# A change to a kernel

A Trainium2 kernel in raw Bass. Each change is traced through the code before it is run; then its result is given, and at the end why.

## The inputs

From the reference program:

~~~python
kernel_name = 'mk_conv_preact_d1_conv_nhwc32_7d4a07'
~~~

The reference program's inputs, by name, type and shape:

~~~text
x: float32 [128, 224, 32, 32]
L0_conv_Wq: float32 [224, 224]
L0_conv_Wk: float32 [224, 224]
L0_conv_Wv: float32 [224, 224]
L0_conv_Wo: float32 [224, 224]
L0_conv_bo: float32 [224]
L0_conv_pos_emb: float32 [1, 1, 8, 16, 16]
L0_conv_scale: float32 [1]
~~~

## The kernel

This version passes the check below. Parts that the changes do not touch are left out, as marked.

~~~python
from contextlib import ExitStack
import concourse.bass as bass
from concourse import mybir
from concourse.alu_op_type import AluOpType as ALU
ACT = mybir.ActivationFunctionType
AX = mybir.AxisListType
F32 = mybir.dt.float32
I32 = mybir.dt.int32
F16 = mybir.dt.float16
B, C, HH, WW = 128, 224, 32, 32
WS = 8
NW = HH // WS
TOK = HH * WW
CH, CP = 2, C // 2
HEADS = 8
D = C // HEADS
DP = 32
HG = 2
HPG = HEADS // HG
WIN = NW * NW
PAIRS = 4
TILE = 128
T2 = 2
STEPS = B * TOK // (T2 * TILE)
HALVES = STEPS // 2
HTOK = TOK // 2
HROWS = WS // 2
G = 16
GROUP_N = C * HH * (WW // G)
EPS = 1e-5
MASK = -1e30
X_SCALE = 16.0
W_BITS = 12
PASSES = ((0, 0), (0, 1), (1, 0))
UNIT = T2 * HG * HPG
XBUFS = 6
QBUFS = 3
VBUFS = 8
LOAD_LEAD, SUM_LEAD, RSQ_LEAD, TOT_LEAD, STAT_LEAD = 15, 14, 13, 12, 11
NORM_LEAD, SPLIT_LEAD, PROJ_LEAD = 9, 5, 4
PV_LAG, OUT_LAG, FINAL_LAG, STORE_LAG = 2, 3, 4, 7
PERIOD = 4 * XBUFS
FIRST = -LOAD_LEAD
LOOP_AT = 12
ROUNDS = (STEPS - LOAD_LEAD - LOOP_AT) // PERIOD
LOOP_END = LOOP_AT + ROUNDS * PERIOD
LAST = STEPS + STORE_LAG - 3
def build(nc, x, wq, wk, wv, wo, bo, pos, scale, out):
    ctx = ExitStack()
    with ctx:
        def sb(name, shape, dt=F32):
            return ctx.enter_context(nc.sbuf_tensor(name, shape, dt))
        def ps(name, shape):
            return ctx.enter_context(nc.psum_tensor(name, shape, F32))
        def sem(name):
            return ctx.enter_context(nc.semaphore(name))
# ... lines 57 to 59 left out
        both = sb("both", [CP, 2, 2 * G])
        st = sb("st", [CP, 2 * G])
        var = sb("var", [CP, G])
        half_var = sb("half_var", [CP, G])
# ... lines 64 to 79 left out
        sc = sb("sc", [128, 2, UNIT * 32])
        mx = sb("mx", [128, 2, UNIT])
        sm = sb("sm", [128, 2, UNIT])
        rs = sb("rs", [128, 2, UNIT])
        pt_f = sb("pt_f", [128, 2, UNIT * 32])
        p_bd = sb("p_bd", [128, 2, PAIRS, UNIT * 32])
        ohi = sb("ohi", [128, 2, T2 * HG, WIN, WS], F16)
        olo = sb("olo", [128, 2, T2 * HG, WIN, WS], F16)
        wqk = sb("wqk", [CP, 2, CH, 2 * 256], F16)
# ... lines 89 to 101 left out
        s_scale = sb("s_scale", [128, 1])
        pos_sb = sb("pos_sb", [128, 2, T2, HG, 2, 2, WIN])
        pos_in = sc[:, 0, 0:HEADS * 32].rearrange("p (h c n) -> p h c n", c=2, n=WIN)
        ones = sb("ones", [128, 128])
        ps_qk = (ps("ps_q", [128, HTOK]), ps("ps_k", [128, HTOK]))
        ps_v = ps("ps_v", [128, T2, 256])
        ps_out = ps("ps_out", [128, 512])
        ps_s = ps("ps_s", [128, 2, 512])
        ps_o = ps("ps_o", [128, UNIT * 32])
        ps_tot = ps("ps_tot", [128, 2 * G])
        x_loaded = [[sem(f"x_loaded{ch}_{s}") for s in range(XBUFS)] for ch in range(CH)]
        y_stored = [[sem(f"y_stored{ch}_{s}") for s in range(XBUFS)] for ch in range(CH)]
        weights_loaded = sem("weights_loaded")
# ... lines 115 to 125 left out
        summed = sem("summed")
        joined = sem("joined")
        totals = sem("totals")
        stats = sem("stats")
        refined = sem("refined")
        factors_ready = sem("factors_ready")
        mean_ready = sem("mean_ready")
# ... lines 133 to 139 left out
        q_kept = sem("q_kept")
        k_kept = sem("k_kept")
        v_kept = sem("v_kept")
        k_placed = [sem(f"k_placed{n}") for n in range(2)]
        p_placed = [sem(f"p_placed{n}") for n in range(2)]
        scored = sem("scored")
        biased = sem("biased")
        maxed = sem("maxed")
# ... lines 148 to 153 left out
        pv_done = sem("pv_done")
        o_hi = sem("o_hi")
        o_lo = sem("o_lo")
        projected = sem("projected")
        final = sem("final")
        STAT_OPS = 7
        NEWTON = 3
        ROOT_OPS = 4 * NEWTON
        N_ZEROED = 8
        def wait(eng, s, n, i, per_round):
            if isinstance(i, int):
                if n > 0:
                    eng.wait_ge(s, n)
            else:
                assert n > 0
                eng.wait_ge(s, n + i * per_round)
        def rounds(eng, step, **prepare):
            for t in range(FIRST, LOOP_AT):
                if f"before_{-t}" in prepare:
                    prepare[f"before_{-t}"]()
                step(t, 0)
            with nc.Fori(0, ROUNDS, engines=[eng.engine], hint_back_edge=True) as i:
                for t in range(LOOP_AT, LOOP_AT + PERIOD):
                    step(t, i)
            for t in range(LOOP_END, LAST + 1):
                step(t, 0)
        def per_step(eng, s, g, i, each=1):
            wait(eng, s, each * (g + 1), i, each * PERIOD)
        def per_half(eng, s, h, i, each=1):
            wait(eng, s, each * (h + 1), i, each * PERIOD // 2)
        def per_image(eng, s, b, i, each=1):
            wait(eng, s, each * (b + 1), i, each * PERIOD // 4)
        def keys_placed(eng, h, i):
            each = 16 * HPG
            wait(eng, k_placed[h % 2], each * (h // 2 + 1), i, each * PERIOD // 4)
        def probs_placed(eng, g, i):
            each = 16 * PAIRS
            wait(eng, p_placed[g % 2], each * (g // 2 + 1), i, each * PERIOD // 2)
        def image_at(t, lead):
            b, r = divmod(t + lead, 4)
            return b if r == 0 and 0 <= b < B else None
        def half_at(t, lead):
            h, r = divmod(t + lead, 2)
            return h if r == 0 and 0 <= h < HALVES else None
        def is_step(g):
            return 0 <= g < STEPS
        def by_channel_half(ap):
            return ap.rearrange("p c (x n) -> p c x n", n=WIN)
        def half_of_xn(h):
            rows = xn[:, (h // 2) % 2, (h % 2) * HROWS:(h % 2 + 1) * HROWS]
            return rows.rearrange("p r a b (c q) d -> p c (r a b) (q d)", c=CH)
        def in_x_order(ap):
            return ap.rearrange("p (u c n) -> p u n c", u=T2 * HG, n=WIN)
        block = ctx.enter_context(nc.Block())
        @block.sync
        def _(sp):
            n_w = 0
            def load_x(b, ch, i):
                if b is None:
                    return
                c = slice(ch * CP, ch * CP + CP)
                wait(sp, y_stored[ch][b % XBUFS], 16 * (b // XBUFS), i, 16)
                sp.dma_start(x_sb[:, b % XBUFS, ch],
                             x[b + i * XBUFS, c].rearrange("p y z -> p (y z)") if isinstance(i, int)
                             else x[bass.ds(b + i * XBUFS, 1), c].rearrange("o p y z -> p (o y z)")
                             ).then_inc(x_loaded[ch][b % XBUFS], 16)
            def store_y(b, ch, i):
                if b is None:
                    return
                c = slice(ch * CP, ch * CP + CP)
                per_step(sp, final, 4 * b + 3, i)
                sp.dma_start(out[b + i * XBUFS, c].rearrange("p y z -> p (y z)") if isinstance(i, int)
                             else out[bass.ds(b + i * XBUFS, 1), c].rearrange("o p y z -> p (o y z)"),
                             x_sb[:, b % XBUFS, ch]).then_inc(y_stored[ch][b % XBUFS], 16)
            def load_weights(dst, src):
                sp.dma_start(dst, src).then_inc(weights_loaded, 16)
            load_x(0, 0, 0)
            load_x(0, 1, 0)
# ... lines 232 to 236 left out
            for ch in range(CH):
                load_weights(wv_f[:, ch, :], wv[ch * CP:(ch + 1) * CP, :])
                n_w += 1
            sp.wait_ge(zeroed, N_ZEROED)
            for hg in range(HG):
                for h in range(HPG):
                    row = (hg * HPG + h) * D
                    load_weights(wo_f[h * DP:h * DP + D, hg, :], wo[row:row + D, :])
                    n_w += 1
            assert n_w == N_WEIGHTS
            def step(t, i):
                if t > FIRST + 1:
                    load_x(image_at(t, LOAD_LEAD), 0, i)
                    load_x(image_at(t, LOAD_LEAD - 1), 1, i)
                g = t - 1
                if is_step(g):
                    per_step(sp, turned, g, i)
                    for pr in range(PAIRS):
                        sp.dma_start(p_bd[pr * 32:pr * 32 + 32, g % 2, pr, :],
                                     pt_f[pr * 32:pr * 32 + 32, g % 2, :]).then_inc(p_placed[g % 2], 16)
                u = t + PROJ_LEAD
                if is_step(u) and u % 2 == 1:
                    h = u // 2
                    per_step(sp, k_kept, u, i)
                    for hd in range(HPG):
                        p = slice(hd * DP, hd * DP + DP)
                        sp.dma_start(k_bd[p, h % 2, :, hd % 2, :], k_cut[p, h % 2]).then_inc(k_placed[h % 2], 16)
                store_y(image_at(t, -STORE_LAG), 0, i)
                store_y(image_at(t, -STORE_LAG - 1), 1, i)
            rounds(sp, step)
            for ch in range(CH):
                for s in range(XBUFS):
                    sp.wait_ge(y_stored[ch][s], 16 * ((B - s + XBUFS - 1) // XBUFS))
        @block.tensor
        def _(pe):
            def split_product(dst, w_parts, x_parts, chunks=CH, waits=None):
                n = 0
                for a, c in PASSES:
                    for ch in range(chunks):
                        if waits is not None and n == 3 * chunks - 1:
                            waits()
                        last = nc.tensor.matmul(dst, w_parts(a, ch), x_parts(c, ch),
                                                start=(n == 0), stop=(n == 3 * chunks - 1))
                        n += 1
                return last
            x_parts = (xhi, xlo)
            o_parts = (ohi, olo)
            def project_qk(u, j, waits=None):
                h, hg = divmod(u, 2)
                c0 = (j * HG + hg) * 128
                return split_product(ps_qk[j][:, :], lambda a, ch: wqk[:, a, ch, c0:c0 + 128],
                                     lambda c, ch: x_parts[c][:, h % 2, ch, :], CH, waits)
            def project_v(g):
                for t2 in range(T2):
                    tok = ((g % 2) * T2 + t2) * TILE
                    last = split_product(ps_v[:, t2, 0:C],
                                         lambda a, ch: x_parts[a][:, (g // 2) % 2, ch, tok:tok + TILE],
                                         lambda c, ch: wv_s[:, c, ch, :])
                return last
            def score(g):
                h = g // 2
                for t2 in range(T2):
                    for hg in range(HG):
                        col = (t2 * HG + hg) * 64
                        for half in range(2):
                            rows = slice(half * 64, half * 64 + 64)
                            for pr in range(PAIRS):
                                tok = ((g % 2) * T2 + t2) * TILE + pr * 32
                                last = nc.tensor.matmul(
                                    ps_s[pr * 32:pr * 32 + 32, half, col:col + 64].rearrange("p (h j) -> p h j", j=32),
                                    q_sb[rows, h % QBUFS, hg, tok:tok + 32],
                                    k_bd[rows, h % 2, hg, :, tok:tok + 32], start=True, stop=True)
                return last
            def weigh_values(g):
                for t2 in range(T2):
                    for hg in range(HG):
                        for h in range(HPG):
                            unit = (((h // 2) * T2 + t2) * HG + hg) * 2 + h % 2
                            col = (t2 * HG + hg) * 128
                            last = nc.tensor.matmul(
                                ps_o[h * 32:h * 32 + 32, col:col + 128].rearrange("p (r j) -> p r j", j=32),
                                v_sb[:, g % VBUFS, t2, hg * HPG + h, :],
                                p_bd[:, g % 2, :, unit * 32:unit * 32 + 32], start=True, stop=True)
                return last
            def step(t, i):
                u = t + PROJ_LEAD
                def score_waits():
                    g = t + 1
                    if is_step(g):
                        if g % 2 == 0:
                            keys_placed(pe, g // 2, i)
                            per_step(pe, q_kept, g + 1, i)
                        per_step(pe, biased, g - 1, i)
                if is_step(u):
                    if u % 2 == 0:
                        per_half(pe, x_hi, u // 2, i)
                        per_half(pe, x_lo, u // 2, i)
                    per_step(pe, q_kept, u - 1, i)
                    project_qk(u, 0).then_inc(q_done, 1)
                    per_step(pe, v_kept, u - 1, i)
                    project_v(u).then_inc(v_done, 1)
                    per_step(pe, k_kept, u - 1, i)
                    project_qk(u, 1, score_waits).then_inc(k_done, 1)
                else:
                    score_waits()
                if is_step(t + 1):
                    score(t + 1).then_inc(scored, 1)
                g = t - PV_LAG
                if is_step(g):
                    probs_placed(pe, g, i)
                    per_step(pe, v_kept, g, i)
                    per_step(pe, o_lo, g - 1, i)
                    weigh_values(g).then_inc(pv_done, 1)
                g = t - OUT_LAG
                if is_step(g):
                    per_step(pe, o_lo, g, i)
                    per_step(pe, final, g - 1, i)
                    for ch in range(CH):
                        last = split_product(
                            ps_out[0:CP, ch * 256:ch * 256 + 256].rearrange("p (nh t y) -> p nh t y", nh=NW, t=T2),
                            lambda a, hg: wo_s[:, a, hg, ch * CP:(ch + 1) * CP],
                            lambda c, hg: o_parts[c][:, g % 2, hg::HG].rearrange("p t (nh nw) c -> p nh t (nw c)", nh=NW), HG)
                    last.then_inc(projected, 1)
                b = image_at(t, TOT_LEAD)
                if b is not None:
                    per_image(pe, joined, b, i)
                    wait(pe, stats, STAT_OPS * (b - 1) + 1, i, STAT_OPS * XBUFS)
                    nc.tensor.matmul(ps_tot[0:CP, :], ones[0:CP, 0:CP], both[:, b % 2],
                                     start=True, stop=True).then_inc(totals, 1)
            def bound_weights():
                pe.wait_ge(w_absmax, 4)
                nc.tensor.matmul(ps_out[:, 0:4], ones[:, :], w_max[:, :], start=True, stop=True).then_inc(w_bounded, 1)
            def weights_split():
                pe.wait_ge(pads_zeroed, 4)
                pe.wait_ge(w_hi, 3)
                pe.wait_ge(w_lo, 3)
            pe.wait_ge(zeroed, N_ZEROED)
            rounds(pe, step, before_11=bound_weights, before_4=weights_split)
        @block.scalar
        def _(act):
            def load_positions():
                act.wait_ge(zeroed, N_ZEROED)
                nc.scalar.dma_start(scale_sb[:, :], scale.partition_broadcast(128)).then_inc(small_loaded, 16)
                nc.scalar.dma_start(bo_sb[:, :], bo.rearrange("(ch p) -> p ch", p=CP),
                                    allow_slow_non_contiguous=True).then_inc(small_loaded, 16)
                for pr in range(PAIRS):
                    for c2 in range(2):
                        p0 = pr * 32 + c2 * WIN
                        nc.scalar.dma_start(pos_in[p0:p0 + WIN, :, c2, :],
                                            pos[0, 0].rearrange("h n m -> n h m")).then_inc(small_loaded, 16)
            def weights_split():
                act.wait_ge(small_loaded, 16 * N_SMALL)
                act.wait_ge(w_lo, 3)
                act.wait_ge(pads_zeroed, 4)
            def square(b, ch, i):
                if b is None:
                    return
                wait(act, x_loaded[ch][b % XBUFS], 16 * (b // XBUFS + 1), i, 16)
                wait(act, summed, 2 * CH * (b - 1) + CH + ch + 1, i, 2 * CH * XBUFS)
                nc.scalar.activation(sq[:, ch, :], x_sb[:, b % XBUFS, ch], ACT.Square).then_inc(squared, 1)
            def add_bias(b, ch, i):
                if b is None:
                    return
                per_image(act, normed, b, i, G)
                wait(act, summed, 2 * CH * b + CH, i, 2 * CH * XBUFS)
                nc.scalar.activation(x_sb[:, b % XBUFS, ch], x_sb[:, b % XBUFS, ch], ACT.Identity,
                                     bias=bo_sb[:, ch:ch + 1]).then_inc(bias_added, 1)
            def normalize(t, n, i):
                b, r = divmod(t + NORM_LEAD, 4)
                if not 0 <= b < B:
                    return
                if r == 0 and n == 0:
                    per_image(act, factors_ready, b, i, 2)
                    per_half(act, x_hi, 2 * (b - 2) + 1, i)
                    per_half(act, x_lo, 2 * (b - 2) + 1, i)
                for grp in (4 * r + 2 * n, 4 * r + 2 * n + 1):
                    nw, c4 = divmod(grp, NW)
                    nc.scalar.activation(
                        xn[:, b % 2, :, c4, :, :, nw].rearrange("p r c q -> p q r c"),
                        x_sb[:, b % XBUFS].rearrange("p ch (nh r w) -> p (ch nh) r w", nh=NW, w=WW)[:, :, :, 2 * grp:2 * grp + 2],
                        ACT.Identity, bias=norm_add[:, b % 2, grp:grp + 1],
                        scale=norm_mul[:, b % 2, grp:grp + 1]).then_inc(normed, 1)
            def step(t, i):
                h = half_at(t, SPLIT_LEAD)
                if h is not None:
                    per_image(act, normed, h // 2, i, G)
                    per_step(act, k_done, 2 * (h - 2) + 1, i)
                    nc.scalar.activation(by_channel_half(xhi[:, h % 2]), half_of_xn(h), ACT.Copy).then_inc(x_hi, 1)
                u = t + PROJ_LEAD
                if is_step(u):
                    h, hg = divmod(u, 2)
                    per_step(act, q_done, u, i)
                    per_step(act, scored, 2 * (h - QBUFS) + 1, i)
                    nc.scalar.activation(q_sb[:, h % QBUFS, hg], ps_qk[0][:, :], ACT.Copy).then_inc(q_kept, 1)
                square(image_at(t, SUM_LEAD), 0, i)
                square(image_at(t, SUM_LEAD - 1), 1, i)
                if is_step(u):
                    per_step(act, v_done, u, i)
                    per_step(act, pv_done, u - VBUFS, i)
                    nc.scalar.activation(v_sb[:, u % VBUFS, :, :, 0:D],
                                         ps_v[:, :, 0:C].rearrange("p t (h d) -> p t h d", d=D), ACT.Copy).then_inc(v_kept, 1)
                if is_step(t):
                    per_step(act, shifted, t, i)
                    nc.scalar.activation(sc[:, t % 2], sc[:, t % 2], ACT.Exp).then_inc(exped, 1)
                normalize(t, 0, i)
                if is_step(u):
                    h, hg = divmod(u, 2)
                    per_step(act, k_done, u, i)
                    per_step(act, scored, 2 * (h - 2) + 1, i)
                    nc.scalar.activation(k_cut[:, h % 2, hg], ps_qk[1][:, :], ACT.Copy).then_inc(k_kept, 1)
                normalize(t, 1, i)
                add_bias(image_at(t, SPLIT_LEAD - 1), 0, i)
                add_bias(image_at(t, SPLIT_LEAD - 2), 1, i)
                g = t - PV_LAG
                if is_step(g):
                    per_step(act, pv_done, g, i)
                    per_step(act, projected, g - 2, i)
                    nc.scalar.activation(ohi[:, g % 2], in_x_order(ps_o[:, :]), ACT.Copy).then_inc(o_hi, 1)
            rounds(act, step, before_12=load_positions, before_4=weights_split)
        @block.vector
        def _(dve):
# ... lines 458 to 461 left out
            nc.vector.memset(minus_scale[:, :], -X_SCALE).then_inc(zeroed, 1)
            nc.vector.memset(ones[:, :], 1.0).then_inc(zeroed, 1)
            nc.vector.memset(three_halves[:, :], 1.5).then_inc(zeroed, 1)
            nc.vector.memset(w_max[:, :], 0.0).then_inc(zeroed, 1)
            nc.vector.memset(k_bd[:, 0].rearrange("p b c d -> p (b c d)"), 0.0).then_inc(pads_zeroed, 1)
            dve.wait_ge(zeroed, N_ZEROED)
            def split_weights():
                dve.wait_ge(weights_loaded, 16 * N_WEIGHTS)
                for n, w in enumerate((wqk_f[:, :, 0:256], wqk_f[:, :, 256:512], wv_f, wo_f)):
                    nc.vector.tensor_reduce(w_max[0:w.shape[0], n:n + 1], w, AX.XY, ALU.max,
                                            apply_absolute_value=True).then_inc(w_absmax, 1)
                dve.wait_ge(w_bounded, 1)
                n_factor = 0
                def factor(ins):
                    nonlocal n_factor
                    n_factor += 1
                    ins.then_inc(w_factor, 1)
                    dve.wait_ge(w_factor, n_factor)
                dve.wait_ge(small_loaded, 16 * N_SMALL)
# ... lines 481 to 490 left out
                for n, (w, parts) in enumerate(((wqk_f[:, :, 0:256], CP), (wqk_f[:, :, 256:512], CP), (wv_f, CP), (wo_f, 128))):
                    nc.vector.tensor_scalar(w, w, factors[0:parts, n:n + 1], None, ALU.mult).then_inc(w_scaled, 1)
                dve.wait_ge(w_scaled, 4)
                for hi, full in ((wqk, wqk_f), (wv_s, wv_f), (wo_s, wo_f)):
                    nc.vector.tensor_copy(hi[:, 0], full).then_inc(w_hi, 1)
                nc.vector.memset(k_bd[:, 1].rearrange("p b c d -> p (b c d)"), 0.0).then_inc(pads_zeroed, 1)
                dve.wait_ge(w_hi, 3)
                for parts, full in ((wqk, wqk_f), (wv_s, wv_f), (wo_s, wo_f)):
                    nc.vector.tensor_tensor(parts[:, 1], full, parts[:, 0], ALU.subtract).then_inc(w_lo, 1)
                for half in range(2):
                    for t2 in range(T2):
                        nc.vector.tensor_copy(pos_sb[:, half, t2].rearrange("p g h c n -> p g (h c n)"),
                                              pos_in.rearrange("p (g a h) c n -> p a g (h c n)", g=HG, a=2)[:, half]).then_inc(pos_spread, 1)
                dve.wait_ge(pos_spread, 2 * T2)
            def stat_op(b, n, i):
                if b is None:
                    return
                if n == 0:
                    per_image(dve, totals, b, i)
                    per_image(dve, factors_ready, b - 1, i, 2)
                mean, msq = st[:, 0:G], st[:, G:2 * G]
                wait(dve, stats, STAT_OPS * b + n, i, STAT_OPS * XBUFS)
                if n == 0:
                    ins = nc.vector.tensor_scalar(st[:, :], ps_tot[0:CP, :], 1.0 / GROUP_N, None, ALU.mult)
                elif n == 1:
                    ins = nc.vector.scalar_tensor_tensor(var[:, :], mean, -1.0, mean, ALU.mult, ALU.mult)
                elif n == 2:
                    ins = nc.vector.tensor_tensor(var[:, :], var[:, :], msq, ALU.add)
                elif n == 3:
                    ins = nc.vector.tensor_scalar(var[:, :], var[:, :], 0.0, EPS, ALU.max, ALU.add)
                elif n == 4:
                    ins = nc.vector.tensor_scalar(half_var[:, :], var[:, :], 0.5, None, ALU.mult)
                elif n == 5:
                    ins = nc.vector.tensor_scalar(guess[:, :], var[:, :].bitcast(I32), 1, None, ALU.logical_shift_right)
                else:
                    ins = nc.vector.tensor_scalar(guess[:, :], guess[:, :], -1.0, float(0x5F3759DF), ALU.mult, ALU.add)
                ins.then_inc(stats, 1)
            by_group = "p (y g w) -> p g y w"
            def group_sums(b, ch, i):
                if b is None:
                    return
                wait(dve, x_loaded[ch][b % XBUFS], 16 * (b // XBUFS + 1), i, 16)
                if ch == 0:
                    per_image(dve, joined, b - 2, i)
                nc.vector.tensor_reduce(part[:, b % 2, ch, 0:G], x_sb[:, b % XBUFS, ch].rearrange(by_group, g=G, w=WW // G),
                                        AX.XY, ALU.add).then_inc(summed, 1)
            def group_squares(b, ch, i):
                if b is None:
                    return
                wait(dve, squared, CH * b + ch + 1, i, CH * XBUFS)
                nc.vector.tensor_reduce(part[:, b % 2, ch, G:2 * G], sq[:, ch].rearrange(by_group, g=G, w=WW // G),
                                        AX.XY, ALU.add).then_inc(summed, 1)
            def add_out(g, i):
                if not is_step(g):
                    return
                b = g // 4
                per_step(dve, projected, g, i)
                if g % 4 == 0:
                    per_image(dve, bias_added, b, i, CH)
                r0 = (g % 4) * T2
                xr = x_sb[:, b % XBUFS].rearrange("p ch (nh y) -> p (ch nh) y", nh=NW)[:, :, r0 * WW:(r0 + T2) * WW]
                nc.vector.scalar_tensor_tensor(
                    xr, ps_out[0:CP, :].rearrange("p (q y) -> p q y", q=CH * NW),
                    out_scale[0:CP, :], xr, ALU.mult, ALU.add).then_inc(final, 1)
            def step(t, i):
                rows = sc[:, t % 2].rearrange("p (u c) -> p u c", c=32)
                stat_b = image_at(t, STAT_LEAD)
                stat_op(stat_b, 0, i)
                g = t - OUT_LAG
                if is_step(g):
                    per_step(dve, o_hi, g, i)
                    nc.vector.tensor_tensor(olo[:, g % 2], in_x_order(ps_o[:, :]), ohi[:, g % 2],
                                            ALU.subtract).then_inc(o_lo, 1)
                if is_step(t):
                    per_step(dve, scored, t, i)
                    per_step(dve, turned, t - 2, i)
                    nc.vector.scalar_tensor_tensor(
                        sc[:, t % 2].rearrange("p (a c) -> p a c", a=2), ps_s[:, :, 0:256], s_scale[:, :],
                        pos_sb[:].rearrange("p a t g h c n -> p a (t g h c n)"),
                        ALU.mult, ALU.add).then_inc(biased, 1)
                stat_op(stat_b, 1, i)
                if is_step(t):
                    per_step(dve, biased, t, i)
                    nc.vector.reduce_max(mx[:, t % 2], rows, axis=AX.X).then_inc(maxed, 1)
                stat_op(stat_b, 2, i)
                if is_step(t - 1):
                    per_step(dve, probs, t - 1, i)
                    per_step(dve, pv_done, t - 3, i)
                    nc.vector.transpose(pt_f[:, (t - 1) % 2], sc[:, (t - 1) % 2]).then_inc(turned, 1)
                stat_op(stat_b, 3, i)
                add_out(t - FINAL_LAG, i)
                stat_op(stat_b, 4, i)
                stat_op(stat_b, 5, i)
                group_sums(image_at(t, SUM_LEAD), 0, i)
                group_sums(image_at(t, SUM_LEAD - 1), 1, i)
                group_squares(image_at(t, RSQ_LEAD), 0, i)
                group_squares(image_at(t, RSQ_LEAD - 1), 1, i)
                stat_op(stat_b, 6, i)
                if is_step(t):
                    per_step(dve, exped, t, i)
                    nc.vector.reduce_sum(sm[:, t % 2], rows, axis=AX.X).then_inc(row_sum, 1)
                    per_step(dve, row_sum, t, i)
                    nc.vector.reciprocal(rs[:, t % 2], sm[:, t % 2]).then_inc(inverted, 1)
            rounds(dve, step, before_10=split_weights)
        @block.gpsimd
        def _(pool):
            nc.gpsimd.memset(p_bd[:].rearrange("p a b c -> p (a b c)"), 0.0).then_inc(pads_zeroed, 1)
            nc.gpsimd.memset(v_sb[:].rearrange("p a b c d -> p (a b c d)"), 0.0).then_inc(pads_zeroed, 1)
            def join(b, i):
                if b is None:
                    return
                per_image(pool, summed, b, i, 2 * CH)
                per_image(pool, totals, b - 2, i)
                nc.gpsimd.tensor_tensor(both[:, b % 2], part[:, b % 2, 0], part[:, b % 2, 1], ALU.add).then_inc(joined, 1)
            def root(b, k, i):
                if b is None:
                    return
                if k == 0:
                    per_image(pool, stats, b, i, STAT_OPS)
                y = guess[:, :].bitcast(F32) if k == 0 else rstd[:, :]
                for n, (out_, left, right, op) in enumerate((
                        (newton, y, y, ALU.mult),
                        (newton, newton[:, :], half_var[:, :], ALU.mult),
                        (newton, three_halves[:, :], newton[:, :], ALU.subtract),
                        (rstd, y, newton[:, :], ALU.mult))):
                    wait(pool, refined, ROOT_OPS * b + 4 * k + n, i, ROOT_OPS * XBUFS)
                    nc.gpsimd.tensor_tensor(out_[:, :], left, right, op).then_inc(refined, 1)
            def norm_factors(b, i):
                if b is None:
                    return
                per_image(pool, refined, b, i, ROOT_OPS)
                per_image(pool, normed, b - 2, i, G)
                wait(pool, factors_ready, 2 * b, i, 2 * XBUFS)
                nc.gpsimd.tensor_tensor(norm_mul[:, b % 2], rstd[:, :], plus_scale[:, :], ALU.mult).then_inc(factors_ready, 1)
                nc.gpsimd.tensor_tensor(mean_s[:, :], st[:, 0:G], minus_scale[:, :], ALU.mult).then_inc(mean_ready, 1)
                per_image(pool, mean_ready, b, i)
                nc.gpsimd.tensor_tensor(norm_add[:, b % 2], mean_s[:, :], rstd[:, :], ALU.mult).then_inc(factors_ready, 1)
            def step(t, i):
                rows = sc[:, t % 2].rearrange("p (u c) -> p u c", c=32)
                by_row = (128, UNIT, 32)
                if is_step(t):
                    per_step(pool, maxed, t, i)
                    nc.gpsimd.tensor_tensor(rows, rows, mx[:, t % 2].unsqueeze(2).broadcast_to(by_row),
                                            ALU.subtract).then_inc(shifted, 1)
                root(image_at(t, STAT_LEAD - 1), 1, i)
                root(image_at(t, STAT_LEAD - 1), 2, i)
                h = half_at(t, SPLIT_LEAD)
                if h is not None:
                    per_half(pool, x_hi, h, i)
                    per_step(pool, k_done, 2 * (h - 2) + 1, i)
                    nc.gpsimd.tensor_tensor(
                        by_channel_half(xlo[:, h % 2]), half_of_xn(h), by_channel_half(xhi[:, h % 2]), ALU.subtract).then_inc(x_lo, 1)
                join(image_at(t, TOT_LEAD), i)
                if is_step(t):
                    per_step(pool, inverted, t, i)
                    nc.gpsimd.tensor_tensor(rows, rows, rs[:, t % 2].unsqueeze(2).broadcast_to(by_row),
                                            ALU.mult).then_inc(probs, 1)
                norm_factors(image_at(t, STAT_LEAD - 1), i)
                root(image_at(t, STAT_LEAD), 0, i)
            pool.wait_ge(zeroed, N_ZEROED)
            rounds(pool, step)
N_WEIGHTS = 2 * CH + CH + HG * HPG
N_SMALL = 2 * PAIRS + 2
_INS = ["x", "L0_conv_Wq", "L0_conv_Wk", "L0_conv_Wv", "L0_conv_Wo", "L0_conv_bo", "L0_conv_pos_emb", "L0_conv_scale"]
def kernel(**inputs):
# ... lines 656 to 660 left out
    for name in _INS:
        a = np.ascontiguousarray(inputs[name])
        arrays[f"in_{name}"] = a
        args.append(nc.dram_tensor(f"in_{name}", a.shape, F32, kind="ExternalInput").ap())
    out = nc.dram_tensor("out_y", (B, C, HH, WW), F32, kind="ExternalOutput").ap()
# ... lines 666 to 669 left out
~~~

## The check

Each version is built for the chip and then run in the instruction-level simulator with its race detector on. The run must end, and the outputs must be finite and agree with the reference within bounds. A version can fail by a data race, a semaphore race, a deadlock, NaN or inf, wrong values, a read of memory that it has not written, or a refusal by the build. The simulator fills memory that was never written with NaN and refuses most reads of bytes that still belong to an earlier tile.

## Change 1, to the kernel above

~~~diff
--- before.py
+++ after.py
@@ -36,9 +36,10 @@
 XBUFS = 6
 QBUFS = 3
 VBUFS = 8
-LOAD_LEAD, SUM_LEAD, RSQ_LEAD, TOT_LEAD, STAT_LEAD = 15, 14, 13, 12, 11
+PBUFS = 4
+LOAD_LEAD, SUM_LEAD, RSQ_LEAD, JOIN_LEAD, TOT_LEAD, STAT_LEAD = 15, 14, 13, 12, 11, 11
 NORM_LEAD, SPLIT_LEAD, PROJ_LEAD = 9, 5, 4
-PV_LAG, OUT_LAG, FINAL_LAG, STORE_LAG = 2, 3, 4, 7
+O_LAG, OUT_LAG, FINAL_LAG, STORE_LAG = 3, 4, 5, 8
 PERIOD = 4 * XBUFS
 FIRST = -LOAD_LEAD
 LOOP_AT = 12
@@ -82,7 +83,7 @@
         sm = sb("sm", [128, 2, UNIT])
         rs = sb("rs", [128, 2, UNIT])
         pt_f = sb("pt_f", [128, 2, UNIT * 32])
-        p_bd = sb("p_bd", [128, 2, PAIRS, UNIT * 32])
+        p_bd = sb("p_bd", [128, PBUFS, PAIRS, UNIT * 32])
         ohi = sb("ohi", [128, 2, T2 * HG, WIN, WS], F16)
         olo = sb("olo", [128, 2, T2 * HG, WIN, WS], F16)
         wqk = sb("wqk", [CP, 2, CH, 2 * 256], F16)
@@ -106,9 +107,9 @@
         ps_qk = (ps("ps_q", [128, HTOK]), ps("ps_k", [128, HTOK]))
         ps_v = ps("ps_v", [128, T2, 256])
         ps_out = ps("ps_out", [128, 512])
-        ps_s = ps("ps_s", [128, 2, 512])
-        ps_o = ps("ps_o", [128, UNIT * 32])
-        ps_tot = ps("ps_tot", [128, 2 * G])
+        ps_s = ps("ps_s", [128, 2, 2, 256])
+        ps_o = [ps(f"ps_o{n}", [128, UNIT * 32]) for n in range(2)]
+        ps_tot = ps_v[0:CP, 0, C:C + 2 * G]
         x_loaded = [[sem(f"x_loaded{ch}_{s}") for s in range(XBUFS)] for ch in range(CH)]
         y_stored = [[sem(f"y_stored{ch}_{s}") for s in range(XBUFS)] for ch in range(CH)]
         weights_loaded = sem("weights_loaded")
@@ -126,6 +127,7 @@
         summed = sem("summed")
         joined = sem("joined")
         totals = sem("totals")
+        means = sem("means")
         stats = sem("stats")
         refined = sem("refined")
         factors_ready = sem("factors_ready")
@@ -141,7 +143,7 @@
         k_kept = sem("k_kept")
         v_kept = sem("v_kept")
         k_placed = [sem(f"k_placed{n}") for n in range(2)]
-        p_placed = [sem(f"p_placed{n}") for n in range(2)]
+        p_placed = [sem(f"p_placed{n}") for n in range(PBUFS)]
         scored = sem("scored")
         biased = sem("biased")
         maxed = sem("maxed")
@@ -156,7 +158,7 @@
         o_lo = sem("o_lo")
         projected = sem("projected")
         final = sem("final")
-        STAT_OPS = 7
+        STAT_OPS = 6
         NEWTON = 3
         ROOT_OPS = 4 * NEWTON
         N_ZEROED = 8
@@ -188,7 +190,7 @@
             wait(eng, k_placed[h % 2], each * (h // 2 + 1), i, each * PERIOD // 4)
         def probs_placed(eng, g, i):
             each = 16 * PAIRS
-            wait(eng, p_placed[g % 2], each * (g // 2 + 1), i, each * PERIOD // 2)
+            wait(eng, p_placed[g % PBUFS], each * (g // PBUFS + 1), i, each * PERIOD // PBUFS)
         def image_at(t, lead):
             b, r = divmod(t + lead, 4)
             return b if r == 0 and 0 <= b < B else None
@@ -245,15 +247,12 @@
                     n_w += 1
             assert n_w == N_WEIGHTS
             def step(t, i):
-                if t > FIRST + 1:
-                    load_x(image_at(t, LOAD_LEAD), 0, i)
-                    load_x(image_at(t, LOAD_LEAD - 1), 1, i)
                 g = t - 1
                 if is_step(g):
                     per_step(sp, turned, g, i)
                     for pr in range(PAIRS):
-                        sp.dma_start(p_bd[pr * 32:pr * 32 + 32, g % 2, pr, :],
-                                     pt_f[pr * 32:pr * 32 + 32, g % 2, :]).then_inc(p_placed[g % 2], 16)
+                        sp.dma_start(p_bd[pr * 32:pr * 32 + 32, g % PBUFS, pr, :],
+                                     pt_f[pr * 32:pr * 32 + 32, g % 2, :]).then_inc(p_placed[g % PBUFS], 16)
                 u = t + PROJ_LEAD
                 if is_step(u) and u % 2 == 1:
                     h = u // 2
@@ -263,6 +262,9 @@
                         sp.dma_start(k_bd[p, h % 2, :, hd % 2, :], k_cut[p, h % 2]).then_inc(k_placed[h % 2], 16)
                 store_y(image_at(t, -STORE_LAG), 0, i)
                 store_y(image_at(t, -STORE_LAG - 1), 1, i)
+                if t > FIRST + 1:
+                    load_x(image_at(t, LOAD_LEAD), 0, i)
+                    load_x(image_at(t, LOAD_LEAD - 1), 1, i)
             rounds(sp, step)
             for ch in range(CH):
                 for s in range(XBUFS):
@@ -286,6 +288,12 @@
                 c0 = (j * HG + hg) * 128
                 return split_product(ps_qk[j][:, :], lambda a, ch: wqk[:, a, ch, c0:c0 + 128],
                                      lambda c, ch: x_parts[c][:, h % 2, ch, :], CH, waits)
+            def total(b, i):
+                if b is None:
+                    return
+                per_image(pe, joined, b, i)
+                per_image(pe, means, b - 1, i)
+                nc.tensor.matmul(ps_tot, ones[0:CP, 0:CP], both[:, b % 2], start=True, stop=True).then_inc(totals, 1)
             def project_v(g):
                 for t2 in range(T2):
                     tok = ((g % 2) * T2 + t2) * TILE
@@ -303,7 +311,7 @@
                             for pr in range(PAIRS):
                                 tok = ((g % 2) * T2 + t2) * TILE + pr * 32
                                 last = nc.tensor.matmul(
-                                    ps_s[pr * 32:pr * 32 + 32, half, col:col + 64].rearrange("p (h j) -> p h j", j=32),
+                                    ps_s[pr * 32:pr * 32 + 32, half, g % 2, col:col + 64].rearrange("p (h j) -> p h j", j=32),
                                     q_sb[rows, h % QBUFS, hg, tok:tok + 32],
                                     k_bd[rows, h % 2, hg, :, tok:tok + 32], start=True, stop=True)
                 return last
@@ -314,18 +322,17 @@
                             unit = (((h // 2) * T2 + t2) * HG + hg) * 2 + h % 2
                             col = (t2 * HG + hg) * 128
                             last = nc.tensor.matmul(
-                                ps_o[h * 32:h * 32 + 32, col:col + 128].rearrange("p (r j) -> p r j", j=32),
+                                ps_o[g % 2][h * 32:h * 32 + 32, col:col + 128].rearrange("p (r j) -> p r j", j=32),
                                 v_sb[:, g % VBUFS, t2, hg * HPG + h, :],
-                                p_bd[:, g % 2, :, unit * 32:unit * 32 + 32], start=True, stop=True)
+                                p_bd[:, g % PBUFS, :, unit * 32:unit * 32 + 32], start=True, stop=True)
                 return last
             def step(t, i):
                 u = t + PROJ_LEAD
                 def score_waits():
                     g = t + 1
-                    if is_step(g):
-                        if g % 2 == 0:
-                            keys_placed(pe, g // 2, i)
-                            per_step(pe, q_kept, g + 1, i)
+                    if is_step(g) and g % 2 == 0:
+                        keys_placed(pe, g // 2, i)
+                        per_step(pe, q_kept, g + 1, i)
                         per_step(pe, biased, g - 1, i)
                 if is_step(u):
                     if u % 2 == 0:
@@ -334,19 +341,26 @@
                     per_step(pe, q_kept, u - 1, i)
                     project_qk(u, 0).then_inc(q_done, 1)
                     per_step(pe, v_kept, u - 1, i)
+                    if image_at(t - 1, TOT_LEAD) is not None:
+                        per_image(pe, means, image_at(t - 1, TOT_LEAD), i)
+                    total(image_at(t, TOT_LEAD), i)
                     project_v(u).then_inc(v_done, 1)
                     per_step(pe, k_kept, u - 1, i)
                     project_qk(u, 1, score_waits).then_inc(k_done, 1)
                 else:
+                    total(image_at(t, TOT_LEAD), i)
                     score_waits()
-                if is_step(t + 1):
-                    score(t + 1).then_inc(scored, 1)
-                g = t - PV_LAG
-                if is_step(g):
+                if is_step(t + 1) and t % 2 == 1:
+                    score(t + 1)
+                    score(t + 2).then_inc(scored, 1)
+                g = t - 3
+                if is_step(g) and g % 2 == 0:
                     probs_placed(pe, g, i)
-                    per_step(pe, v_kept, g, i)
+                    probs_placed(pe, g + 1, i)
+                    per_step(pe, v_kept, g + 1, i)
                     per_step(pe, o_lo, g - 1, i)
                     weigh_values(g).then_inc(pv_done, 1)
+                    weigh_values(g + 1).then_inc(pv_done, 1)
                 g = t - OUT_LAG
                 if is_step(g):
                     per_step(pe, o_lo, g, i)
@@ -357,12 +371,6 @@
                             lambda a, hg: wo_s[:, a, hg, ch * CP:(ch + 1) * CP],
                             lambda c, hg: o_parts[c][:, g % 2, hg::HG].rearrange("p t (nh nw) c -> p nh t (nw c)", nh=NW), HG)
                     last.then_inc(projected, 1)
-                b = image_at(t, TOT_LEAD)
-                if b is not None:
-                    per_image(pe, joined, b, i)
-                    wait(pe, stats, STAT_OPS * (b - 1) + 1, i, STAT_OPS * XBUFS)
-                    nc.tensor.matmul(ps_tot[0:CP, :], ones[0:CP, 0:CP], both[:, b % 2],
-                                     start=True, stop=True).then_inc(totals, 1)
             def bound_weights():
                 pe.wait_ge(w_absmax, 4)
                 nc.tensor.matmul(ps_out[:, 0:4], ones[:, :], w_max[:, :], start=True, stop=True).then_inc(w_bounded, 1)
@@ -394,6 +402,13 @@
                 wait(act, x_loaded[ch][b % XBUFS], 16 * (b // XBUFS + 1), i, 16)
                 wait(act, summed, 2 * CH * (b - 1) + CH + ch + 1, i, 2 * CH * XBUFS)
                 nc.scalar.activation(sq[:, ch, :], x_sb[:, b % XBUFS, ch], ACT.Square).then_inc(squared, 1)
+            def keep_means(b, i):
+                if b is None:
+                    return
+                per_image(act, totals, b, i)
+                per_image(act, factors_ready, b - 1, i, 2)
+                wait(act, stats, STAT_OPS * (b - 1) + 2, i, STAT_OPS * XBUFS)
+                nc.scalar.activation(st[:, :], ps_tot, ACT.Copy, scale=1.0 / GROUP_N).then_inc(means, 1)
             def add_bias(b, ch, i):
                 if b is None:
                     return
@@ -426,12 +441,12 @@
                 if is_step(u):
                     h, hg = divmod(u, 2)
                     per_step(act, q_done, u, i)
-                    per_step(act, scored, 2 * (h - QBUFS) + 1, i)
+                    per_half(act, scored, h - QBUFS, i)
                     nc.scalar.activation(q_sb[:, h % QBUFS, hg], ps_qk[0][:, :], ACT.Copy).then_inc(q_kept, 1)
-                square(image_at(t, SUM_LEAD), 0, i)
-                square(image_at(t, SUM_LEAD - 1), 1, i)
                 if is_step(u):
                     per_step(act, v_done, u, i)
+                keep_means(image_at(t, TOT_LEAD), i)
+                if is_step(u):
                     per_step(act, pv_done, u - VBUFS, i)
                     nc.scalar.activation(v_sb[:, u % VBUFS, :, :, 0:D],
                                          ps_v[:, :, 0:C].rearrange("p t (h d) -> p t h d", d=D), ACT.Copy).then_inc(v_kept, 1)
@@ -442,16 +457,18 @@
                 if is_step(u):
                     h, hg = divmod(u, 2)
                     per_step(act, k_done, u, i)
-                    per_step(act, scored, 2 * (h - 2) + 1, i)
+                    per_half(act, scored, h - 2, i)
                     nc.scalar.activation(k_cut[:, h % 2, hg], ps_qk[1][:, :], ACT.Copy).then_inc(k_kept, 1)
                 normalize(t, 1, i)
                 add_bias(image_at(t, SPLIT_LEAD - 1), 0, i)
                 add_bias(image_at(t, SPLIT_LEAD - 2), 1, i)
-                g = t - PV_LAG
+                square(image_at(t, SUM_LEAD), 0, i)
+                square(image_at(t, SUM_LEAD - 1), 1, i)
+                g = t - O_LAG
                 if is_step(g):
                     per_step(act, pv_done, g, i)
                     per_step(act, projected, g - 2, i)
-                    nc.scalar.activation(ohi[:, g % 2], in_x_order(ps_o[:, :]), ACT.Copy).then_inc(o_hi, 1)
+                    nc.scalar.activation(ohi[:, g % 2], in_x_order(ps_o[g % 2][:, :]), ACT.Copy).then_inc(o_hi, 1)
             rounds(act, step, before_12=load_positions, before_4=weights_split)
         @block.vector
         def _(dve):
@@ -506,21 +523,19 @@
                 if b is None:
                     return
                 if n == 0:
-                    per_image(dve, totals, b, i)
+                    per_image(dve, means, b, i)
                     per_image(dve, factors_ready, b - 1, i, 2)
                 mean, msq = st[:, 0:G], st[:, G:2 * G]
                 wait(dve, stats, STAT_OPS * b + n, i, STAT_OPS * XBUFS)
                 if n == 0:
-                    ins = nc.vector.tensor_scalar(st[:, :], ps_tot[0:CP, :], 1.0 / GROUP_N, None, ALU.mult)
+                    ins = nc.vector.scalar_tensor_tensor(var[:, :], mean, -1.0, mean, ALU.mult, ALU.mult)
                 elif n == 1:
-                    ins = nc.vector.scalar_tensor_tensor(var[:, :], mean, -1.0, mean, ALU.mult, ALU.mult)
+                    ins = nc.vector.tensor_tensor(var[:, :], var[:, :], msq, ALU.add)
                 elif n == 2:
-                    ins = nc.vector.tensor_tensor(var[:, :], var[:, :], msq, ALU.add)
+                    ins = nc.vector.tensor_scalar(var[:, :], var[:, :], 0.0, EPS, ALU.max, ALU.add)
                 elif n == 3:
-                    ins = nc.vector.tensor_scalar(var[:, :], var[:, :], 0.0, EPS, ALU.max, ALU.add)
+                    ins = nc.vector.tensor_scalar(half_var[:, :], var[:, :], 0.5, None, ALU.mult)
                 elif n == 4:
-                    ins = nc.vector.tensor_scalar(half_var[:, :], var[:, :], 0.5, None, ALU.mult)
-                elif n == 5:
                     ins = nc.vector.tensor_scalar(guess[:, :], var[:, :].bitcast(I32), 1, None, ALU.logical_shift_right)
                 else:
                     ins = nc.vector.tensor_scalar(guess[:, :], guess[:, :], -1.0, float(0x5F3759DF), ALU.mult, ALU.add)
@@ -555,37 +570,34 @@
             def step(t, i):
                 rows = sc[:, t % 2].rearrange("p (u c) -> p u c", c=32)
                 stat_b = image_at(t, STAT_LEAD)
-                stat_op(stat_b, 0, i)
                 g = t - OUT_LAG
                 if is_step(g):
                     per_step(dve, o_hi, g, i)
-                    nc.vector.tensor_tensor(olo[:, g % 2], in_x_order(ps_o[:, :]), ohi[:, g % 2],
+                    nc.vector.tensor_tensor(olo[:, g % 2], in_x_order(ps_o[g % 2][:, :]), ohi[:, g % 2],
                                             ALU.subtract).then_inc(o_lo, 1)
                 if is_step(t):
-                    per_step(dve, scored, t, i)
+                    per_half(dve, scored, t // 2, i)
                     per_step(dve, turned, t - 2, i)
                     nc.vector.scalar_tensor_tensor(
-                        sc[:, t % 2].rearrange("p (a c) -> p a c", a=2), ps_s[:, :, 0:256], s_scale[:, :],
+                        sc[:, t % 2].rearrange("p (a c) -> p a c", a=2), ps_s[:, :, t % 2], s_scale[:, :],
                         pos_sb[:].rearrange("p a t g h c n -> p a (t g h c n)"),
                         ALU.mult, ALU.add).then_inc(biased, 1)
-                stat_op(stat_b, 1, i)
                 if is_step(t):
                     per_step(dve, biased, t, i)
                     nc.vector.reduce_max(mx[:, t % 2], rows, axis=AX.X).then_inc(maxed, 1)
-                stat_op(stat_b, 2, i)
                 if is_step(t - 1):
                     per_step(dve, probs, t - 1, i)
-                    per_step(dve, pv_done, t - 3, i)
+                    if is_step(t - 3):
+                        probs_placed(dve, t - 3, i)
+                    per_step(dve, pv_done, t - 5, i)
                     nc.vector.transpose(pt_f[:, (t - 1) % 2], sc[:, (t - 1) % 2]).then_inc(turned, 1)
-                stat_op(stat_b, 3, i)
                 add_out(t - FINAL_LAG, i)
-                stat_op(stat_b, 4, i)
-                stat_op(stat_b, 5, i)
+                for n in range(STAT_OPS):
+                    stat_op(stat_b, n, i)
                 group_sums(image_at(t, SUM_LEAD), 0, i)
                 group_sums(image_at(t, SUM_LEAD - 1), 1, i)
                 group_squares(image_at(t, RSQ_LEAD), 0, i)
                 group_squares(image_at(t, RSQ_LEAD - 1), 1, i)
-                stat_op(stat_b, 6, i)
                 if is_step(t):
                     per_step(dve, exped, t, i)
                     nc.vector.reduce_sum(sm[:, t % 2], rows, axis=AX.X).then_inc(row_sum, 1)
@@ -640,7 +652,7 @@
                     per_step(pool, k_done, 2 * (h - 2) + 1, i)
                     nc.gpsimd.tensor_tensor(
                         by_channel_half(xlo[:, h % 2]), half_of_xn(h), by_channel_half(xhi[:, h % 2]), ALU.subtract).then_inc(x_lo, 1)
-                join(image_at(t, TOT_LEAD), i)
+                join(image_at(t, JOIN_LEAD), i)
                 if is_step(t):
                     per_step(pool, inverted, t, i)
                     nc.gpsimd.tensor_tensor(rows, rows, rs[:, t % 2].unsqueeze(2).broadcast_to(by_row),
~~~

### Trace

1. The diff, hunk by hunk.
   - Constants: PBUFS=4, JOIN_LEAD=12, TOT_LEAD 12→11, STAT_LEAD stays 11, O_LAG=3, OUT/FINAL/STORE lags 4/5/8.
   - `p_bd` gets 4 slots. `ps_s` is [128,2,2,256], `ps_o` becomes two tensors, and `ps_tot` becomes columns 224:256 of `ps_v`.
   - Semaphore `means` is new, `p_placed` has 4, STAT_OPS is 6, and `probs_placed` is re-indexed.
   - SP: loads move after stores, and `p_bd` uses `g % PBUFS`.
   - PE: `total` moves between the q projection and `project_v`; scores and value products go in pairs; the old total block goes.
   - ACT: `keep_means` is new, squares move later, `scored` is counted per half, and `ohi` uses O_LAG.
   - DVE: one stat op is removed and the others move after `add_out`; the transpose gains a `p_placed` wait.
   - Pool: `join` uses JOIN_LEAD.

2. Constants and end of run. STEPS=512, ROUNDS=(512-15-12)//24=20, LOOP_END=492, LAST=517. The store of image 127, channel half 1, falls at t=508+9=517. `add_out(511)` falls at t=516. The tail is covered.

3. Space. PSUM needs q 1, k 1, v 1, out 1, `ps_s` 2 and `ps_o` 2, which is 8 banks and exactly fits. `p_bd` grows from 16 to 32 KiB per partition. Some SBUF declarations are left out, so an exact total cannot be formed. An estimate from the shapes used is about 195 KiB, against the roughly 208 KiB usable that the Trainium skill's SBUF page gives.

4. `p_bd` slots. Can the DMA for g+4 fill the count for g? `turned(g+4)` comes after `per_step(dve, pv_done, t - 5, i)`, which is pv_done of g. PE issued that product only after `probs_placed(pe, g, i)`. The count is 64*(g//4+1), plus 384 per round, which equals 64*6. Overwriting `pt_f` is guarded by `probs_placed(dve, t - 3, i)`. Closed for both.

5. Paired scores. At t=-1 PE issues score(0) and score(1), then one increment. At t=509 it issues 510 and 511. Each pair waits for biased(g-1), so both column halves of both banks are free. The two row tiles (`half`) still go to separate banks, since 2*256 fp32 is one 2 KiB bank. DVE waits for t//2+1, which covers the pair.

6. `ps_o`. The pair (g, g+1) waits for o_lo(g-1), the last reader of slot (g+1)%2 and later than the reader of slot g%2. For t'=3 the pair is 0 and 1 with no wait; for t'=5 it is 2 and 3 with o_lo≥2. ACT's o_hi(0) at step 3 needs pv_done≥1 from the end of PE step 3. That PE step needs biased(3) from DVE, which does not need ACT step 3's o_hi. No cycle arises here.

7. `ps_tot` inside the `ps_v` bank. `total` comes after `v_kept(u-1)`. `keep_means` runs after the v_done(u) wait, so it does not meet `project_v(u)`. PE at the next step waits for means of that image. By the PSUM page of the Trainium skill, `start` clears written bits over the bank and not data, so the sums in columns 224:256 survive `project_v`. At t=-4 the read of image 1's sums at ACT step -7 precedes ACT's x_hi(0) at step -5, and PE waits for that. The bank use holds in steady state.

8. `st` reuse. `keep_means` waits for factors_ready≥2b (Pool has read the mean) and stats≥6(b-1)+2 (ops 0 and 1 are done). Overwriting is ordered. The activation reads PSUM and writes SBUF, which is legal.

9. The first images: does the moved `total` still precede everything that depends on it? `rounds` calls `prepare["before_11"]` ahead of step(-11). The prologue hooks are `before_11=bound_weights` on PE and `before_10=split_weights` on DVE. With TOT_LEAD=11, `image_at(-11, 11)` gives image 0, so `total(0)` sits in PE step -11, after `bound_weights`. Under the old lead of 12 it sat in PE step -12, ahead of the hook.

10. What releases `bound_weights`? It begins with `pe.wait_ge(w_absmax, 4)`. The four increments are the `tensor_reduce(w_max...)` operations printed in DVE's `split_weights`, called just before DVE step -10. DVE must therefore finish step -11 first.

11. DVE step -11 by hand: `stat_b = image_at(-11, 11)` = 0. None of the g, t or t-1 items is a step. Then `for n in range(STAT_OPS): stat_op(stat_b, n, i)` starts with `per_image(dve, means, b, i)`, which is means≥1. The only increment of `means` is ACT's `keep_means`, whose b=0 call is at ACT step -11 behind `per_image(act, totals, b, i)`, totals≥1. The only increment of `totals` is PE's `total(0)` in step -11.

12. The ring is closed. PE waits w_absmax≥4 before `total(0)`. DVE waits means≥1 before it reaches `split_weights`. ACT waits totals≥1 before it increments means. All three values are otherwise 0. Could left-out lines inside `split_weights` help? They lie after the four reductions and in the same function, behind the same DVE wait. Each engine takes its own stream in order, so no schedule escapes.

13. Does an earlier fault intervene? Up to t=-12 the program loads image 0, sums and squares it, and joins it at Pool step -12 (JOIN_LEAD=12, summed≥4 from DVE step -12). ACT's squares at -14 and -13 need only x_loaded. These complete with ordered accesses.

14. Weighing: slot, bank and count changes hold by the printed waits. The one-step shift of `total` crosses the weight-bound hook, leaving PE, ACT and DVE in a ring at t=-11. It is met first and on every schedule. The forecast is a deadlock.

Verdict before the run: it deadlocks (chance of passing: 3 in 100).

### Result

The version deadlocked.

~~~text
DeadlockException: Deadlock detected!
simulate(): machine quiescent with 36 timeline(s) still parked — deadlock:
  core 0 I-6236: parked on SemWait { wait: SyncWait { sync_type: semaphore, id: 138, ant_name: Some("totals"), wait_mode: sem_ge_imm, wait_value: Some(1), wait_reg: None }, receive_overhead_ns: 8 }
  core 0 I-74: parked on SemWait { wait: SyncWait { sync_type: semaphore, id: 152, ant_name: Some("k_kept"), wait_mode: sem_ge_imm, wait_value: Some(2), wait_reg: None }, receive_overhead_ns: 0 }
  core 0 I-7751: parked on SemWait { wait: SyncWait { sync_type: semaphore, id: 139, ant_name: Some("means"), wait_mode: sem_ge_imm, wait_value: Some(1), wait_reg: None }, receive_overhead_ns: 7 }
[cut]
~~~

## Trying a fix

Steps 9 to 12 found it: `totals` and `means`, each parked at 1, are the ACT and DVE waits of that ring; `k_kept` at 2 is SP waiting downstream. The message is cut before `w_absmax`. PE's hook must follow `total(0)`, so it moves to `before_10`, beside `split_weights`.

~~~diff
--- before.py
+++ after.py
@@ -380,5 +380,5 @@
                 pe.wait_ge(w_lo, 3)
             pe.wait_ge(zeroed, N_ZEROED)
-            rounds(pe, step, before_11=bound_weights, before_4=weights_split)
+            rounds(pe, step, before_10=bound_weights, before_4=weights_split)
         @block.scalar
         def _(act):
~~~

PE step -11 now issues `total(0)` once `joined` reaches 1, so `means` releases DVE into `split_weights`, and its four reductions release `bound_weights`. No wait or count changes. `ps_out` is not used by a projection until step 4. The main risk is a second fault hidden behind this early deadlock: the paired scores, `ps_tot` beside the values, or the unseen SBUF total. The counts and slot waits recounted for those agree. Chance of passing: 80 in 100.

The patched version passed the check.

The run confirms that the moved hook cures the fault; the patched version was not run on a chip. No wait is added, and the whole change is kept. PE's weight-bound product follows `total(0)`, as it did in the kernel before the change. The "must" in "PE's hook must follow `total(0)`" is too strong: by the printed waits, running `split_weights` at `before_11` on DVE would open the ring as well (not run).

## Why change 1 failed

A hook is part of its engine's stream: `rounds` runs it before the named step, so whatever its wait needs on another engine must not depend on a later instruction of the same stream. In the kernel before the change, `TOT_LEAD` 12 placed image 0's total in PE step -12, ahead of the hook, and that kept the ring open.

On a chip. It would hang too (not run): the ring consists of real semaphore waits, and the Trainium skill's page on debugging hangs lists unsatisfiable waits as a cause.

The trace in hindsight. The forecast of a deadlock was right, and by the real cause. Step 9 decided it, by placing `total(0)` after the hook; steps 10 to 12 closed the ring.

Step 11 is false in "The only increment of `totals` is PE's `total(0)` in step -11": `total(1)` in PE step -7 and every later image increment it too. They stand later in PE's stream, so the ring holds. Step 9's list of the prologue hooks is incomplete: PE and ACT also have `before_4=weights_split`, and ACT has `before_12=load_positions`. None of these changes the ring.

Step 3's "about 195 KiB" is an estimate that rests partly on left-out declarations. The patched version differs from the failing one only in the step before which PE's hook runs, so its pass settles space and the build's acceptance. It also supports the slot, bank and count findings of steps 4 to 8 in the simulator.

To carry over. When a producer is moved to another step in a software-pipelined kernel, place it against the one-off prologue hooks of every engine, and follow each hook's wait back through the first steps for a ring.
